# A change to a kernel

A Trainium2 kernel in raw Bass. Each change is traced through the code before it is run; then its result is given, and at the end why.

## The inputs

From the reference program:

~~~python
kernel_name = 'mk_xattn_seq_d2_seqx_r8_94ce6d'
~~~

The reference program's inputs, by name, type and shape:

~~~text
x: float32 [4, 256, 256]
ctx_2048: float32 [4, 256, 256]
mask_BxS2_bf1: bool [4, 256]
L0_xattn_Wq: float32 [256, 256]
L0_xattn_Wk: float32 [256, 256]
L0_xattn_Wv: float32 [256, 256]
L0_xattn_Wo: float32 [256, 256]
L0_xattn_ln_gamma: float32 [256]
L0_xattn_ln_beta: float32 [256]
L0_xattn_gate: float32 [1]
L1_xattn_ln1_scale: float32 [256]
L1_xattn_ln1_offset: float32 [256]
L1_xattn_wq1: float32 [256, 2048]
L1_xattn_bq1: float32 [2048]
L1_xattn_wk1: float32 [256, 2048]
L1_xattn_bk1: float32 [2048]
L1_xattn_wv1: float32 [256, 2048]
L1_xattn_bv1: float32 [2048]
L1_xattn_wo1: float32 [2048, 256]
L1_xattn_bo1: float32 [256]
L1_xattn_bias_k1: float32 [1, 1, 16, 128]
L1_xattn_bias_v1: float32 [1, 1, 16, 128]
L1_xattn_ln2_scale: float32 [256]
L1_xattn_ln2_offset: float32 [256]
L1_xattn_wq2: float32 [256, 2048]
L1_xattn_bq2: float32 [2048]
L1_xattn_wk2: float32 [256, 2048]
L1_xattn_bk2: float32 [2048]
L1_xattn_wv2: float32 [256, 2048]
L1_xattn_bv2: float32 [2048]
L1_xattn_wo2: float32 [2048, 256]
L1_xattn_bo2: float32 [256]
L1_xattn_bias_k2: float32 [1, 1, 16, 128]
L1_xattn_bias_v2: float32 [1, 1, 16, 128]
L1_xattn_ln_mlp_scale: float32 [256]
L1_xattn_ln_mlp_offset: float32 [256]
L1_xattn_w_fc1: float32 [256, 1024]
L1_xattn_b_fc1: float32 [1024]
L1_xattn_w_fc2: float32 [1024, 256]
L1_xattn_b_fc2: float32 [256]
~~~

## The kernel

This version passes the check below. Parts that the changes do not touch are left out, as marked.

~~~python
from contextlib import ExitStack
import numpy as np
import concourse.bass as bass
from concourse import mybir
from concourse.alu_op_type import AluOpType as ALU
ACT = mybir.ActivationFunctionType
F32 = mybir.dt.float32
F32R = mybir.dt.float32r
U8 = mybir.dt.uint8
AX_X = mybir.AxisListType.X
P = 128
BATCH, SEQ, HID = 4, 256, 256
KT = HID // P
ROWS = BATCH * SEQ
RT = ROWS // P
HEADS = 16
EPS = 1e-5
HD0 = HID // HEADS
HG0 = 4
NG0 = HEADS // HG0
SCALE0 = float(HD0) ** -0.5
LAYERS = 2
HD = 128
GH = 2
GROUPS = HEADS // GH
GW = GH * HD
SCALE = float(HD) ** -0.5
TOK = SEQ + 1
KW = SEQ + 2
BWR = HEADS + 2
STEPS = 16
# ... lines 32 to 38 left out
C_V, C_Q, C_K, C_SMALL, C_O, C_BV, C_END = 0, 512, 1024, 1536, 1542, 2054, 2054 + 2 * GH * BWR
C_LN, C_GATE, C_B1, C_MASK, C_COLS = 0, 16, 17, 25, 29
C0_Q, C0_K, C0_V, C0_O, C0_END = 0, 1024, 2048, 2560, 3584
def first_body(j):
    return isinstance(j, int) and j == 0
def build_program(nc, x_rows, x_t, ctx_rows, ctx_t, mask_rows, cols, ident_in, w0, wg, bo18, w2, b2, out):
    with ExitStack() as ctx:
        def sb(name, shape, dt=F32, on=ctx):
            return on.enter_context(nc.sbuf_tensor(name, shape, dt))
        def sem(name):
            return ctx.enter_context(nc.semaphore(name))
        bank = [ctx.enter_context(nc.psum_tensor(f"bank{i}", [P, 512], F32)) for i in range(8)]
        prm = sb("prm", [P, C_COLS])
        ident = sb("ident", [P, P])
        x = sb("x", [P, RT, HID])
        ctxH, ctxL = sb("ctxH", [P, KT, ROWS], F32R), sb("ctxL", [P, KT, ROWS], F32R)
        hH, hL = sb("hH", [P, KT, ROWS], F32R), sb("hL", [P, KT, ROWS], F32R)
        ln_st = sb("ln_st", [P, RT, 6])
        ln_mv = sb("ln_mv", [P, RT, 2])
        ln_sd = sb("ln_sd", [P, RT])
        ln_rs = sb("ln_rs", [P, RT])
# ... lines 60 to 65 stand in the diff
        sm = sb("sm", [P, 4, 2])
        rs = sb("rs", [P, 4, 2])
        l0 = ctx.enter_context(ExitStack())
        w0H, w0L = sb("w0H", [P, C0_END], F32R, l0), sb("w0L", [P, C0_END], F32R, l0)
        q0 = sb("q0", [P, NG0, ROWS], F32, l0)
        k0H, k0L = sb("k0H", [P, NG0, ROWS], F32R, l0), sb("k0L", [P, NG0, ROWS], F32R, l0)
        v0 = sb("v0", [P, RT, HID], F32, l0)
        mask8 = sb("mask8", [P, ROWS], U8, l0)
# ... lines 74 to 101 stand in the diff
        aH, aL = sb("aH", [P, 2, GH, 512], F32R, l1), sb("aL", [P, 2, GH, 512], F32R, l1)
        pr = sb("pr", [P, 2, 2, TOK], F32, l1)
        ptH, ptL = sb("ptH", [P, 2, 512], F32R, l1), sb("ptL", [P, 2, 512], F32R, l1)
        pb = sb("pb", [P, RT, BWR], F32, l1)
        pbT = sb("pbT", [BWR, ROWS], F32, l1)
        bo = sb("bo", [BWR, LAYERS, HID], F32, l1)
        bw = sb("bw", [BWR, HID], F32, l1)
# ... lines 109 to 112 left out
        d_prm, d_ident, d_crows, d_w0, d_xt, d_ct, d_x, d_mask = [
            sem(n) for n in ("d_prm", "d_ident", "d_crows", "d_w0", "d_xt", "d_ct", "d_x", "d_mask")]
        d_wa, d_wo, d_bo, d_w2, d_b2, d_out, d_w0q = [
            sem(n) for n in ("d_wa", "d_wo", "d_bo", "d_w2", "d_b2", "d_out", "d_w0q")]
        ln_stat, ln_agg, ln_sqrt, ln_rcp, ln_xn, ln_tr, ln_y_done, ln_hi, ln_lo = [
            sem(n) for n in ("ln_stat", "ln_agg", "ln_sqrt", "ln_rcp", "ln_xn", "ln_tr", "ln_y_done", "ln_hi", "ln_lo")]
        sp_hi, sp_lo, c_hi, c_lo = sem("sp_hi"), sem("sp_lo"), sem("c_hi"), sem("c_lo")
        mask_s, mask_ready, v0p_zero = sem("mask_s"), sem("mask_ready"), sem("v0p_zero")
        v0_cp = sem("v0_cp")
        gate_t = sem("gate_t")
        pj_mm, pj_hi, pj_lo = sem("pj_mm"), sem("pj_hi"), sem("pj_lo")
        vp_hi, vp_lo, mk_cp = sem("vp_hi"), sem("vp_lo"), sem("mk_cp")
        g_qm, g_s, g_max, g_exp, g_rs, g_norm = [
            sem(n) for n in ("g_qm", "g_s", "g_max", "g_exp", "g_rs", "g_norm")]
        g_t, g_pth, g_ptl, g_pv, g_ah, g_al, g_wo, g_add = [
            sem(n) for n in ("g_t", "g_pth", "g_ptl", "g_pv", "g_ah", "g_al", "g_wo", "g_add")]
        w_hi_b = sem("w_hi_b")
        w_hi, w_v, w_q, w_k, w_o, bv_d = sem("w_hi"), sem("w_v"), sem("w_q"), sem("w_k"), sem("w_o"), sem("bv_d")
        kb_cp, pb_ones = sem("kb_cp"), sem("pb_ones")
# ... lines 132 to 138 left out
        m_whi, m_w, m_xb, f1_mm, f1_gelu, f1_hi, f1_lo, f2_mm, f2_add = [
            sem(n) for n in ("m_whi", "m_w", "m_xb", "f1_mm", "f1_gelu", "f1_hi", "f1_lo", "f2_mm", "f2_add")]
        as_f32 = lambda ap: ap.bitcast(F32)
        def three_passes(pe, dst, lhs, rhs, first, last):
# ... lines 143 to 162 stand in the diff
            if last and k >= 14:
                return {14: (8, 9), 15: (10, 11), 17: (12, 13), 18: (14, 15)}.get(k, ())
            return () if first and k < WO_LAG else (k - WO_LAG,)
        def value_bank(j, m):
            return bank[2] if first_body(j) and m in (1, 3) else bank[6]
        def output_bank(m, last):
            return bank[4] if last and m >= 8 and m % 2 == 1 else bank[7]
# ... lines 170 to 183 stand in the diff
            sp.wait_ge(g_add, 2 * BATCH)
            sp.dma_start(bo[:, :, :], bo18).then_inc(d_bo, 16)
            sp.dma_start(w2raw[:, :], w2).then_inc(d_w2, 16)
            sp.dma_start(b2b[:, :], b2).then_inc(d_b2, 16)
            with sp.Fori(1, LAYERS * GROUPS + 1) as n:
                sp.wait_ge(w_k, n)
                sp.dma_start(stage[:, 0:C_O], wg[n, :, 0:C_O]).then_inc(d_wa, 16)
                sp.wait_ge(w_o, n)
                sp.dma_start(stage[:, C_O:C_END], wg[n, :, C_O:C_END]).then_inc(d_wo, 16)
            for r in range(RT):
                sp.wait_ge(f2_add, r + 1)
                sp.dma_start(out[r * P:(r + 1) * P, :], res[:, r, :]).then_inc(d_out, 16)
            sp.wait_ge(d_out, 16 * RT)
        @block.tensor
        def _(pe):
            def ln_transposes(n, half):
                pe.wait_ge(ln_xn, n * RT + 4 * half + 4)
                for kt in range(KT):
                    for i in range(4):
                        mm = pe.transpose(bank[2 * half + kt][:, i * P:(i + 1) * P], xn[:, 4 * half + i, kt * P:(kt + 1) * P],
# ... lines 204 to 238 stand in the diff
                    c = C0_V + kt * HID
                    r = slice(i * P, i * P + P)
                    mm = three_passes(pe, dst[:, 0:HID], (anH[:, kt, r], anL[:, kt, r]),
                                      (w0H[:, c:c + HID], w0L[:, c:c + HID]), kt == 0, kt == KT - 1)
                mm.then_inc(pj_mm, 1)
            pe.wait_ge(c_lo, 5)
            pe.wait_ge(pj_lo, 16)
            pe.wait_ge(v0_cp, 8)
            def gated_batch(b, first=False, last=False):
                for k in range(HEADS + (TAIL0 if last else 0)):
                    if k < HEADS:
# ... lines 250 to 252 left out
                        for qt in range(2):
                            lhs = q0m[:, k % 4, qt * P:(qt + 1) * P]
                            dst = bank[k % 2][:, qt * SEQ:(qt + 1) * SEQ]
                            pe.matmul(dst, lhs, k0H[:, k // HG0, bass.ds(b * SEQ, SEQ)], start=True, stop=False)
                            mm = pe.matmul(dst, lhs, k0L[:, k // HG0, bass.ds(b * SEQ, SEQ)], start=False, stop=True)
                        mm.then_inc(g_s, 1)
                    c = k + HEADS - WO_LAG0 if k < HEADS else k - WO_LAG0
                    if 0 <= c < 4 and (k >= HEADS or not first):
# ... lines 261 to 263 left out
                        for g in range(2 * half, 2 * half + 2):
                            q = slice(qt * P, (qt + 1) * P)
                            w = C0_O + g * HID
                            mm = three_passes(pe, bank[6 + qt][:, 0:HID], (a0H[:, g, q], a0L[:, g, q]),
                                              (w0H[:, w:w + HID], w0L[:, w:w + HID]), g == 0, g == NG0 - 1)
                        if half == 1:
                            mm.then_inc(g_wo, 1)
                    m = k - PV_LAG0
                    if (m >= 0 or not first) and m < HEADS:
                        n, head = b * HEADS + m, m % HEADS
                        g = head // HG0
                        if head % HG0 == 0:
                            pe.wait_ge(vp_lo, b * NG0 + m // HG0 + 1)
                            if not (first and m < 2 * HG0):
                                pe.wait_ge(g_al, b * NG0 + m // HG0 - 1)
# ... lines 279 to 285 stand in the diff
                        mm.then_inc(g_pv, 1)
                    m = k - T_LAG0
                    if (m >= 0 or not first) and m < HEADS:
                        n = b * HEADS + m
# ... lines 290 to 292 left out
                        for tt in range(2):
                            for qt in range(2):
                                mm = pe.transpose(bank[2 + m % 2][:, tt * SEQ + qt * P:tt * SEQ + (qt + 1) * P],
                                                  p0[:, m % 4, qt, tt * P:(tt + 1) * P], ident[:, :])
                        mm.then_inc(g_t, 1)
            gated_batch(0, first=True)
            with pe.Fori(1, BATCH - 1) as b:
                gated_batch(b)
            gated_batch(BATCH - 1, last=True)
# ... lines 302 to 308 stand in the diff
                    pe.wait_ge(w_v, L * GROUPS + j * 2 + m // 8 + 1)
                if not (first_body(j) and m < 2):
                    before = 1 if first_body(j) and m < 5 else 0
                    pe.wait_ge(v_lo, L * 64 + j * STEPS + m - before)
                r = slice((bp * 4 + m % 4) * P, (bp * 4 + m % 4 + 1) * P)
                for kt in range(KT):
                    mm = three_passes(pe, value_bank(j, m)[:, 0:GW], (ctxH[:, kt, r], ctxL[:, kt, r]),
                                      weights("v", slot, kt * GW, GW), kt == 0, kt == KT - 1)
                mm.then_inc(v_mm, 1)
            def project_qk(L, j, u, is_q):
                slot, bp, h = (u // 4) % 2, (u // 2) % 2, u % 2
                ready, free, done, to = (w_q, q_lo, q_mm, 4) if is_q else (w_k, k_lo, k_mm, 5)
                if is_q and u == 2 and first_body(j):
                    pe.wait_ge(ln_lo, (L + 1) * 4 + 4)
# ... lines 323 to 326 left out
                inH, inL = (hH, hL) if is_q else (ctxH, ctxL)
                r = slice(bp * 512, bp * 512 + 512)
                for kt in range(KT):
                    if is_q and u == 0 and first_body(j):
                        pe.wait_ge(ln_lo, (L + 1) * 4 + kt + 1)
                    mm = three_passes(pe, bank[to][:, :], weights("q" if is_q else "k", slot, kt * GW + h * HD, HD),
# ... lines 333 to 434 left out
            pe.wait_ge(c_lo, 9)
            with pe.Fori(0, LAYERS) as L:
# ... lines 437 to 443 left out
                body(L, 0, first=True)
                with pe.Fori(1, BODIES - 1) as j:
                    body(L, j)
                body(L, BODIES - 1, last=True)
# ... lines 448 to 454 stand in the diff
                    pe.wait_ge(f1_gelu, i - 1)
                for kt in range(KT):
                    if f == 0:
# ... lines 458 to 464 stand in the diff
            for r in range(RT):
                pe.wait_ge(f1_lo, (r // 4 + 1) * FT)
                if r >= 2:
                    pe.wait_ge(f2_add, r - 1)
                for f in range(FT):
                    q = slice(r * P, (r + 1) * P)
                    c = slice(f * HID, (f + 1) * HID)
                    mm = three_passes(pe, bank[6 + r % 2][:, 0:HID], (gH[:, f, q], gL[:, f, q]),
                                      (w2H[:, c], w2L[:, c]), f == 0, f == FT - 1)
                mm.then_inc(f2_mm, 1)
        @block.scalar
        def _(act):
            def load_table(func):
                act.activation(unread[:, :], prm[:, C_MASK:C_MASK + 1], func)
            def ln_sqrts(n, half):
                act.wait_ge(ln_agg, n * 4 + 2 * half + 2)
                h = slice(4 * half, 4 * half + 4)
                act.activation(ln_sd[:, h], ln_sd[:, h], ACT.Sqrt).then_inc(ln_sqrt, 1)
            def ln_his(n, half, kts=range(KT)):
                for kt in kts:
                    u = 2 * half + kt
                    act.wait_ge(ln_tr, n * 4 + u + 1)
                    if not (first_body(n) and half == 0):
                        act.wait_ge(ln_lo, n * 4 + u - 1)
                    act.nop(nofuse=True)
                    c = C_LN + n * 4 + kt
                    act.activation(ln_y[:, kt, :], bank[2 * half + kt][:, :], ACT.Identity, bias=prm[:, bass.ds(c + 2, 1)],
                                   scale=prm[:, bass.ds(c, 1)]).then_inc(ln_y_done, 1)
                    act.wait_ge(ln_y_done, n * 4 + u + 1)
                    dst = (anH if first_body(n) else hH)[:, kt, half * 512:half * 512 + 512]
                    act.activation(dst, ln_y[:, kt, :], ACT.Copy).then_inc(ln_hi, 1)
            def split_his(parts):
# ... lines 497 to 524 stand in the diff
                    if (m >= 0 or not first) and m < HEADS:
                        n = b * HEADS + m
                        act.wait_ge(g_t, n + 1)
                        if not (first and m < 2):
                            act.wait_ge(g_pv, n - 1)
                        act.activation(pt0H[:, m % 2, :], bank[2 + m % 2][:, :], ACT.Copy).then_inc(g_pth, 1)
                    if k < HEADS:
                        n = b * HEADS + k
                        act.wait_ge(g_max, n + 1)
                        if not (first and k < 4):
                            act.wait_ge(g_t, n - 3)
                        for qt in range(2):
                            e = act.activation(p0[:, k % 4, qt, :], s0[:, k % 2, qt, :], ACT.Exp,
                                               bias=nb[:, k % 4, qt:qt + 1], scale=-1.0,
                                               accum_out=sm[:, k % 4, qt:qt + 1])
                        e.then_inc(g_exp, 1)
                    m = k - PV_LAG0
                    if (m >= 0 or not first) and m < HEADS and m % HG0 == HG0 - 1:
                        g = m // HG0
                        act.wait_ge(g_pv, b * HEADS + m + 1)
                        act.activation(a0H[:, g % NG0, :], bank[4 + g % 2][:, 0:SEQ], ACT.Copy).then_inc(g_ah, 1)
                    if k % HG0 == 0 and k < HEADS and not (last and k == 12):
                        g = k // HG0 + 1
                        if not (first and g < NG0):
                            act.wait_ge(g_pv, b * HEADS + 4 * (g - NG0) + 4)
                        spread_v_hi(b + g // NG0, g % NG0)
# ... lines 551 to 556 left out
            def body(L, j, first=False, last=False):
                for k in range(STEPS + (TAIL if last else 0)):
                    if k < STEPS:
# ... lines 560 to 562 left out
                            act.wait_ge(s_pb, L * 64 + j * STEPS + k - 1)
                        for qt in range(2):
                            e = act.activation(pr[:, k % 2, qt, :], bank[qt][:, 0:TOK], ACT.Exp,
# ... lines 566 to 575 stand in the diff
                        act.activation(pbT[:, i * 512:(i + 1) * 512], bank[6][0:BWR, :], ACT.Copy).then_inc(pbt_cp, 1)
                    if (k >= 2 or not first) and k - 2 < STEPS:
                        m = k - 2
                        _, _, h, b = step(m)
                        act.wait_ge(pv_mm, L * 64 + j * STEPS + m + 1)
                        act.activation(aH[:, (m // 4) % 2, h, b * SEQ:(b + 1) * SEQ], bank[3][:, 0:SEQ],
                                       ACT.Copy).then_inc(a_hi, 1)
                    if (k >= 1 or not first) and k - 1 < STEPS:
                        m = k - 1
                        act.wait_ge(t_mm, L * 64 + j * STEPS + m + 1)
                        act.activation(ptH[:, m % 2, :], bank[2][:, :], ACT.Copy).then_inc(pt_hi, 1)
# ... lines 587 to 595 left out
            def project_qk_hi(L, j, u, is_q):
                g, h = (u // 4) % 2, u % 2
                if is_q:
                    act.wait_ge(q_mm, L * 32 + j * 8 + u + 1)
                    act.activation(qH[:, u % 2, :], bank[4][:, :], ACT.Identity,
                                   bias=small[:, g, h:h + 1]).then_inc(q_hi, 1)
                else:
                    act.wait_ge(k_mm, L * 32 + j * 8 + u + 1)
                    act.activation(kH[:, u % 2, :, 0:SEQ], bank[5][:, :].rearrange("p (b t) -> p b t", b=2),
                                   ACT.Identity, bias=small[:, g, 2 + h:3 + h]).then_inc(k_hi, 1)
            with act.Fori(0, LAYERS) as L:
# ... lines 607 to 610 left out
                project_qk_hi(L, 0, 0, False)
                project_v_hi(L, 0, 2)
                project_v_hi(L, 0, 3)
                load_table(ACT.Exp)
                project_qk_hi(L, 0, 0, True)
                body(L, 0, first=True)
# ... lines 617 to 626 stand in the diff
                if i >= 2:
                    act.wait_ge(f1_lo, i - 1)
                act.activation(gel[:, i % 2, :], bank[4 + i % 2][:, :], ACT.Gelu,
                               bias=prm[:, C_B1 + f:C_B1 + f + 1]).then_inc(f1_gelu, 1)
        @block.vector
        def _(dve):
            def ln_stats(n, r, src):
                dve.bn_stats(ln_st[:, r, :], src).then_inc(ln_stat, 1)
            def ln_vars(n, half):
                h = slice(4 * half, 4 * half + 4)
                dve.wait_ge(ln_stat, n * RT + 4 * half + 4)
# ... lines 638 to 643 left out
            def ln_norms(n, half, src):
# ... lines 645 to 648 left out
                for r in range(4 * half, 4 * half + 4):
                    dve.tensor_scalar(xn[:, r, :], src[:, r, :], ln_mv[:, r, 0:1], ln_rs[:, r:r + 1],
                                      ALU.subtract, ALU.mult).then_inc(ln_xn, 1)
            def ln_los(n, half, kts=range(KT)):
                H, Lo = (anH, anL) if first_body(n) else (hH, hL)
                for kt in kts:
                    dve.wait_ge(ln_hi, n * 4 + 2 * half + kt + 1)
                    r = slice(half * 512, half * 512 + 512)
                    dve.tensor_tensor(Lo[:, kt, r], ln_y[:, kt, :], as_f32(H[:, kt, r]),
                                      ALU.subtract).then_inc(ln_lo, 1)
            def split_los(parts, n0):
                for n, (what, c) in enumerate(parts):
# ... lines 661 to 666 stand in the diff
                for r in range(4 * half, 4 * half + 4):
                    ln_stats(0, r, c_rows[:, r, :])
# ... lines 669 to 702 stand in the diff
                dve.tensor_copy(maskc[:, :], maskb[:, bass.ds(b * SEQ, SEQ)]).then_inc(mk_cp, 1)
                dve.wait_ge(mk_cp, b + 1)
                for k in range(HEADS + (TAIL0 if last else 0)):
# ... lines 706 to 781 left out
            def body(L, j, first=False, last=False):
                for k in range(STEPS + (TAIL + 1 if last else 0)):
                    if k < STEPS:
# ... lines 785 to 789 left out
                        dve.tensor_scalar(nb[:, k % 2, :], mx[:, k % 2, :], -SCALE, None,
                                          ALU.mult).then_inc(s_nb, 1)
# ... lines 792 to 794 left out
                        add_output(L, j, m, last)
                    if last and k == 18:
                        ln_norms(L + 2, 0, x)
# ... lines 798 to 811 stand in the diff
                        dve.wait_ge(a_hi, L * 64 + j * STEPS + m + 1)
                        t = slice(b * SEQ, (b + 1) * SEQ)
                        dve.tensor_tensor(aL[:, (m // 4) % 2, h, t], bank[3][:, 0:SEQ],
                                          as_f32(aH[:, (m // 4) % 2, h, t]), ALU.subtract).then_inc(a_lo, 1)
                    if (k >= 1 or not first) and k - 1 < STEPS:
                        m = k - 1
                        dve.wait_ge(pt_hi, L * 64 + j * STEPS + m + 1)
                        dve.tensor_tensor(ptL[:, m % 2, :], bank[2][:, :], as_f32(ptH[:, m % 2, :]),
                                          ALU.subtract).then_inc(pt_lo, 1)
# ... lines 821 to 823 left out
            with dve.Fori(0, LAYERS) as L:
# ... lines 825 to 831 left out
                project_qk_lo(L, 0, 0, True)
                body(L, 0, first=True)
                with dve.Fori(1, BODIES - 1) as j:
# ... lines 835 to 848 stand in the diff
                dve.tensor_copy(gH[:, f, r], gel[:, i % 2, :]).then_inc(f1_hi, 1)
                dve.wait_ge(f1_hi, i + 1)
                dve.tensor_tensor(gL[:, f, r], gel[:, i % 2, :], as_f32(gH[:, f, r]), ALU.subtract).then_inc(f1_lo, 1)
            dve.wait_ge(m_xb, RT)
            for r in range(RT):
                dve.wait_ge(f2_mm, r + 1)
                dve.tensor_tensor(res[:, r, :], bank[6 + r % 2][:, 0:HID], x[:, r, :], ALU.add).then_inc(f2_add, 1)
        @block.gpsimd
        def _(pool):
            def split(src, hi, lo, count, hi_sem, lo_sem):
                pool.tensor_scalar(hi, src, 1.0, 1.0, ALU.mult, ALU.mult).then_inc(hi_sem, 1)
                pool.wait_ge(hi_sem, count)
                pool.nop(nofuse=True)
                return pool.tensor_tensor(lo, src, as_f32(hi), ALU.subtract).then_inc(lo_sem, 1)
            pool.wait_ge(d_w0, 16)
            pool.nop(nofuse=True)
            for i in range(5):
                c = slice(C0_K + i * 512, C0_K + (i + 1) * 512)
                split(w0raw[:, c], w0H[:, c], w0L[:, c], i + 1, c_hi, c_lo)
            pool.wait_ge(d_ct, 16)
            pool.nop(nofuse=True)
            for i in range(4):
# ... lines 871 to 883 stand in the diff
                                   ALU.mult).then_inc(g_qm, 1)
            def gated_batch(b, first=False, last=False):
                for k in range(HEADS + (1 if last else 0)):
                    if k < HEADS and not (last and k + 2 >= HEADS):
                        if not (first and k < 2):
                            pool.wait_ge(g_s, b * HEADS + k - 1)
                            pool.nop(nofuse=True)
                        masked_q(b + (k + 2) // HEADS, (k + 2) % HEADS)
                    m = k - 1
                    if m >= 0 or not first:
                        pool.wait_ge(g_rs, b * HEADS + m + 1)
                        pool.nop(nofuse=True)
                        for qt in range(2):
# ... lines 897 to 921 stand in the diff
                pool.tensor_tensor(bv[:, :], stage[:, C_BV:C_BV + GH * BWR], stage[:, C_BV + GH * BWR:C_END],
                                   ALU.subtract).then_inc(bv_d, 1)
# ... lines 924 to 930 stand in the diff
                pool.nop(nofuse=True)
                if not (first_body(j) and u < 2):
                    pool.wait_ge(s_mm, L * 64 + j * STEPS + 2 * (u - 1))
                pool.nop(nofuse=True)
                for dst, src in ((kH, kbH), (kL, kbL)):
                    t = pool.tensor_copy(dst[:, u % 2, :, SEQ:KW], as_r(src, g, h))
# ... lines 937 to 939 left out
            def body(L, j, first=False, last=False):
                for k in range(STEPS):
                    if k % 2 == 0 and not (last and k // 2 + 1 >= STEPS // 2):
                        key_bias(L, j, k // 2 + 1)
                    slot, bp, h, b = step(k)
# ... lines 945 to 953 left out
                    head = j * 4 + slot * 2 + h
                    pool.tensor_copy(pb[:, rt:rt + 2, bass.ds(head, 1)], pr[:, k % 2, :, SEQ:TOK]).then_inc(s_pb, 1)
                    g = k // 8
                    n = L * GROUPS + j * 2 + g + 1
                    if k % 8 == 0:
                        split_v(n, (g + 1) % 2)
                    if k % 8 == 1:
                        split_q(n, (g + 1) % 2)
                    if k % 8 == 2:
# ... lines 963 to 972 stand in the diff
                with pool.Fori(1, BODIES - 1) as j:
                    body(L, j)
                body(L, BODIES - 1, last=True)
            pool.wait_ge(d_w2, 16)
            pool.nop(nofuse=True)
# ... lines 978 to 983 left out
def _layout(i):
    f = {k: np.asarray(v) for k, v in i.items()}
    x_rows = f["x"].reshape(ROWS, HID)
    ctx_rows = f["ctx_2048"].reshape(ROWS, HID)
# ... lines 988 to 1002 left out
    w0 = np.ascontiguousarray(np.concatenate(
        [twice(f["L0_xattn_Wq"]), twice(f["L0_xattn_Wk"]), _by_partition(f["L0_xattn_Wv"].T), wo], axis=1))
# ... lines 1005 to 1052 left out
~~~

## The check

Each version is built for the chip and then run in the instruction-level simulator with its race detector on. The run must end, and the outputs must be finite and agree with the reference within bounds. A version can fail by a data race, a semaphore race, a deadlock, NaN or inf, wrong values, a read of memory that it has not written, or a refusal by the build. The simulator fills memory that was never written with NaN and refuses most reads of bytes that still belong to an earlier tile.

## Change 1, to the kernel above

~~~diff
--- before.py
+++ after.py
@@ -60,6 +60,14 @@
         xn = sb("xn", [P, RT, HID])
         ln_y = sb("ln_y", [P, 2, 512])
         stage = sb("stage", [P, C_END])
+        early = ctx.enter_context(ExitStack())
+        xt_raw, ct_raw = sb("xt_raw", [P, KT * ROWS], F32, early), sb("ct_raw", [P, KT * ROWS], F32, early)
+        early.close()
+        wH, wL = [sb("wH0", [P, 2048], F32R)], [sb("wL0", [P, 2048], F32R)]
+        small = sb("small", [P, 2, 6])
+        kbH, kbL = sb("kbH", [P, 2, GH], F32R), sb("kbL", [P, 2, GH], F32R)
+        bv = sb("bv", [P, GH * BWR])
+        bvH, bvL = sb("bvH", [P, 2, GH * BWR], F32R), sb("bvL", [P, 2, GH * BWR], F32R)
         unread = sb("unread", [P, 1])
         mx = sb("mx", [P, 2, 2])
         nb = sb("nb", [P, 4, 2])
@@ -74,28 +82,23 @@
         maskb = sb("maskb", [P, ROWS], F32, l0)
         maskc = sb("maskc", [P, SEQ], F32, l0)
         raws = l0.enter_context(ExitStack())
+        w0raw = sb("w0raw", [P, C0_END], F32, raws)
+        c_rows = sb("c_rows", [P, RT, HID], F32, raws)
         anH, anL = sb("anH", [P, KT, ROWS], F32R, raws), sb("anL", [P, KT, ROWS], F32R, raws)
-        w0raw = sb("w0raw", [P, C0_END], F32, raws)
-        xt_raw = sb("xt_raw", [P, KT * ROWS], F32, raws)
-        ct_raw = sb("ct_raw", [P, KT * ROWS], F32, raws)
-        c_rows = sb("c_rows", [P, RT, HID], F32, raws)
         raws.close()
-        v0p = sb("v0p", [P, 2, HEADS, P], F32R, l0)
-        a0H, a0L = sb("a0H", [P, NG0, SEQ], F32R, l0), sb("a0L", [P, NG0, SEQ], F32R, l0)
         q0m = sb("q0m", [P, 4, SEQ], F32R, l0)
         s0 = sb("s0", [P, 2, 2, SEQ], F32, l0)
         p0 = sb("p0", [P, 4, 2, SEQ], F32, l0)
+        a0H, a0L = sb("a0H", [P, NG0, SEQ], F32R, l0), sb("a0L", [P, NG0, SEQ], F32R, l0)
         pt0H, pt0L = sb("pt0H", [P, 2, 512], F32R, l0), sb("pt0L", [P, 2, 512], F32R, l0)
         l0.close()
+        v0p = [h[:, :, :].rearrange("p k (a c) -> p (k a) c", c=P) for h in (hH, hL)]
         w2raw = sb("w2raw", [P, FT * HID])
         w2H, w2L = sb("w2H", [P, FT * HID], F32R), sb("w2L", [P, FT * HID], F32R)
         b2b = sb("b2b", [P, HID])
-        wH, wL = sb("wH", [P, 2, 2048], F32R), sb("wL", [P, 2, 2048], F32R)
+        wH.append(sb("wH1", [P, 2048], F32R))
+        wL.append(sb("wL1", [P, 2048], F32R))
         l1 = ctx.enter_context(ExitStack())
-        small = sb("small", [P, 2, 6], F32, l1)
-        kbH, kbL = sb("kbH", [P, 2, GH], F32R, l1), sb("kbL", [P, 2, GH], F32R, l1)
-        bv = sb("bv", [P, GH * BWR], F32, l1)
-        bvH, bvL = sb("bvH", [P, 2, GH * BWR], F32R, l1), sb("bvL", [P, 2, GH * BWR], F32R, l1)
         qH, qL = sb("qH", [P, 2, 512], F32R, l1), sb("qL", [P, 2, 512], F32R, l1)
         kH, kL = sb("kH", [P, 2, 2, KW], F32R, l1), sb("kL", [P, 2, 2, KW], F32R, l1)
         vH, vL = sb("vH", [P, 2, 4, GW], F32R, l1), sb("vL", [P, 2, 4, GW], F32R, l1)
@@ -143,20 +146,21 @@
             pe.matmul(dst, lhs[0], rhs[0], start=first, stop=False)
             pe.matmul(dst, lhs[0], rhs[1], start=False, stop=False)
             return pe.matmul(dst, lhs[1], rhs[0], start=False, stop=last)
-        SPLITS = [("xt", c) for c in range(0, 2048, 512)] + [("w0", c) for c in range(C0_Q, C0_K, 512)]
-        N_SPLIT_Q = len(SPLITS)
+        SPLITS = [("xt", 0), ("xt", ROWS), ("w0", C0_Q), ("w0", C0_Q + 512), ("xt", 512), ("xt", ROWS + 512)]
         def split_aps(what, c):
             if what == "xt":
                 kt, r = divmod(c, ROWS)
                 return xt_raw[:, c:c + 512], hH[:, kt, r:r + 512], hL[:, kt, r:r + 512]
             return w0raw[:, c:c + 512], w0H[:, c:c + 512], w0L[:, c:c + 512]
-        def v0_part(b, g):
-            return v0[:, bass.ds(b * 2, 2), g * HG0 * HD0:(g + 1) * HG0 * HD0].rearrange(
-                "p t (j d) -> p t j d", j=HG0)
-        def v0p_part(g, lo):
-            v = v0p[:, :, g * HG0:(g + 1) * HG0, :].rearrange("p t j c -> p t (j c)")
-            c = lo * HD0
-            return bass.AP(tensor=v.tensor, offset=v.offset + c, ap=[list(v.ap[0]), list(v.ap[1]), [P + 2 * HD0, HG0], [1, HD0]])
+        def projected(i):
+            return bank[4 + i % 4 if i < 8 else (4 + i) % 8]
+        def v0_part(b, t, g):
+            return v0[:, bass.ds(b * 2 + t, 1), g * HG0 * HD0:(g + 1) * HG0 * HD0].rearrange(
+                "p t (j d) -> p (t j) d", j=HG0)
+        def v0p_part(t, g, lo):
+            v = v0p[t][:, g * HG0:(g + 1) * HG0, :]
+            return bass.AP(tensor=v.tensor, offset=v.offset + lo * HD0,
+                           ap=[list(v.ap[0]), [P + 2 * HD0, HG0], [1, HD0]])
         def step(k):
             return (k // 8) % 2, (k // 4) % 2, (k // 2) % 2, k % 2
         def outputs_at(k, first, last):
@@ -170,14 +174,14 @@
         block = ctx.enter_context(nc.Block())
         @block.sync
         def _(sp):
-            sp.dma_start(c_rows[:, :, :], ctx_rows.rearrange("(r p) c -> p r c", p=P)).then_inc(d_crows, 16)
+            sp.dma_start(xt_raw[:, :], x_t).then_inc(d_xt, 16)
+            sp.dma_start(w0raw[:, C0_Q:C0_K], w0[:, C0_Q:C0_K]).then_inc(d_w0q, 16)
+            sp.dma_start(mask8[:, :], mask_rows).then_inc(d_mask, 16)
             sp.dma_start(prm[:, :], cols).then_inc(d_prm, 16)
             sp.dma_start(ident[:, :], ident_in).then_inc(d_ident, 16)
-            sp.dma_start(xt_raw[:, :], x_t).then_inc(d_xt, 16)
-            sp.dma_start(w0raw[:, C0_Q:C0_K], w0[:, C0_Q:C0_K]).then_inc(d_w0q, 16)
+            sp.dma_start(c_rows[:, :, :], ctx_rows.rearrange("(r p) c -> p r c", p=P)).then_inc(d_crows, 16)
             sp.dma_start(w0raw[:, C0_K:C0_END], w0[:, C0_K:C0_END]).then_inc(d_w0, 16)
             sp.dma_start(ct_raw[:, :], ctx_t).then_inc(d_ct, 16)
-            sp.dma_start(mask8[:, :], mask_rows).then_inc(d_mask, 16)
             sp.dma_start(x[:, :, :], x_rows.rearrange("(r p) c -> p r c", p=P)).then_inc(d_x, 16)
             sp.dma_start(stage[:, 0:C_O], wg[0, :, 0:C_O]).then_inc(d_wa, 16)
             sp.dma_start(stage[:, C_O:C_END], wg[0, :, C_O:C_END]).then_inc(d_wo, 16)
@@ -204,35 +208,34 @@
                                           ident[:, :])
                     mm.then_inc(ln_tr, 1)
             def proj_bank(i):
-                if i >= 8:
+                if 4 <= i < 12:
+                    pe.wait_ge(pj_lo, i - 3)
+                elif 12 <= i < 16:
+                    pe.wait_ge(ln_y_done, i - 11)
+                elif i >= 16:
                     pe.wait_ge(pj_lo, i - 7)
-                elif i >= 4:
-                    pe.wait_ge(ln_y_done, i - 3)
-                return bank[(4 + i) % 8]
-            pe.wait_ge(d_ident, 16)
-            ln_transposes(0, 0)
-            ln_transposes(0, 1)
-            pe.wait_ge(sp_lo, N_SPLIT_Q)
-            for i in range(8):
-                g, half = divmod(i, 2)
+                return projected(i)
+            def project(i, c0, inH, inL):
+                half, g = divmod(i % 8, NG0)
                 dst = proj_bank(i)
                 for kt in range(KT):
-                    c = C0_Q + kt * 512 + g * P
+                    c = c0 + kt * 512 + g * P
                     r = slice(half * 512, half * 512 + 512)
                     mm = three_passes(pe, dst[:, :], (w0H[:, c:c + P], w0L[:, c:c + P]),
-                                      (hH[:, kt, r], hL[:, kt, r]), kt == 0, kt == KT - 1)
+                                      (inH[:, kt, r], inL[:, kt, r]), kt == 0, kt == KT - 1)
                 mm.then_inc(pj_mm, 1)
+            for half in range(2):
+                pe.wait_ge(sp_lo, 4 + 2 * half)
+                for g in range(NG0):
+                    project(half * NG0 + g, C0_Q, hH, hL)
+                if half == 0:
+                    pe.wait_ge(d_ident, 16)
+                ln_transposes(0, half)
             pe.wait_ge(c_lo, 3)
-            pe.wait_ge(ln_lo, 4)
-            for i in range(8):
-                g, half = divmod(i, 2)
-                dst = proj_bank(8 + i)
-                for kt in range(KT):
-                    c = C0_K + kt * 512 + g * P
-                    r = slice(half * 512, half * 512 + 512)
-                    mm = three_passes(pe, dst[:, :], (w0H[:, c:c + P], w0L[:, c:c + P]),
-                                      (anH[:, kt, r], anL[:, kt, r]), kt == 0, kt == KT - 1)
-                mm.then_inc(pj_mm, 1)
+            for half in range(2):
+                pe.wait_ge(ln_lo, 2 + 2 * half)
+                for g in range(NG0):
+                    project(8 + half * NG0 + g, C0_K, anH, anL)
             for i in range(RT):
                 dst = proj_bank(16 + i)
                 for kt in range(KT):
@@ -279,7 +282,7 @@
                         pe.wait_ge(g_ptl, n + 1)
                         for tt in range(2):
                             for i, src in enumerate((pt0H, pt0L)):
-                                mm = pe.matmul(bank[4 + g % 2][:, 0:SEQ], v0p[:, tt, head, :],
+                                mm = pe.matmul(bank[4 + g % 2][:, 0:SEQ], v0p[tt][:, head, :],
                                                src[:, head % 2, tt * SEQ:(tt + 1) * SEQ],
                                                start=(head % HG0 == 0 and tt == 0 and i == 0),
                                                stop=(head % HG0 == HG0 - 1 and tt == 1 and i == 1))
@@ -302,7 +305,7 @@
             pe.wait_ge(g_add, 2 * BATCH)
             def weights(part, slot, c, n):
                 o = {"v": 0, "q": 512, "k": 1024, "o": 1536}[part] + c
-                return wH[:, slot, o:o + n], wL[:, slot, o:o + n]
+                return wH[slot][:, o:o + n], wL[slot][:, o:o + n]
             def project_v(L, j, m):
                 slot, bp = (m // 8) % 2, (m // 4) % 2
                 if m % 8 == 0:
@@ -448,7 +451,7 @@
             ln_transposes(LAYERS + 1, 0)
             pe.wait_ge(w_o, LAYERS * GROUPS + 1)
             for i in range(2 * FT):
-                if i == 2:
+                if i == 4:
                     ln_transposes(LAYERS + 1, 1)
                 half, f = divmod(i, FT)
                 if i >= 2:
@@ -458,7 +461,7 @@
                         pe.wait_ge(ln_lo, (LAYERS + 1) * 4 + 2 * half + kt + 1)
                     c = slice(kt * FF + f * P, kt * FF + (f + 1) * P)
                     r = slice(half * 512, half * 512 + 512)
-                    mm = three_passes(pe, bank[4 + i % 2][:, :], (wH[:, 0, c], wL[:, 0, c]),
+                    mm = three_passes(pe, bank[4 + i % 2][:, :], (wH[0][:, c], wL[0][:, c]),
                                       (hH[:, kt, r], hL[:, kt, r]), kt == 0, kt == KT - 1)
                 mm.then_inc(f1_mm, 1)
             pe.wait_ge(m_w, 4)
@@ -497,28 +500,34 @@
                 for what, c in parts:
                     src, hi, _ = split_aps(what, c)
                     act.activation(hi, src, ACT.Copy).then_inc(sp_hi, 1)
-            act.wait_ge(d_prm, 16)
-            act.activation(prm[:, C_GATE:C_GATE + 1], prm[:, C_GATE:C_GATE + 1], ACT.Tanh).then_inc(gate_t, 1)
-            ln_sqrts(0, 0)
-            ln_sqrts(0, 1)
+            def project_hi(i):
+                act.wait_ge(pj_mm, i + 1)
+                half, g = divmod(i % 8, NG0)
+                dst = (q0 if i < 8 else k0H)[:, g, half * 512:half * 512 + 512]
+                act.activation(dst.bitcast(F32R), projected(i)[:, :], ACT.Copy).then_inc(pj_hi, 1)
             act.wait_ge(d_xt, 16)
             act.wait_ge(d_w0q, 16)
             split_his(SPLITS)
-            ln_his(0, 0)
-            ln_his(0, 1)
-            for i in range(24):
+            act.wait_ge(d_prm, 16)
+            ln_sqrts(0, 0)
+            ln_sqrts(0, 1)
+            act.activation(prm[:, C_GATE:C_GATE + 1], prm[:, C_GATE:C_GATE + 1], ACT.Tanh).then_inc(gate_t, 1)
+            for half in range(2):
+                for g in range(NG0):
+                    project_hi(half * NG0 + g)
+                ln_his(0, half)
+            for i in range(8, 16):
+                project_hi(i)
+            for i in range(16, 24):
                 act.wait_ge(pj_mm, i + 1)
-                src = bank[(4 + i) % 8]
-                if i < 16:
-                    g, half = divmod(i % 8, 2)
-                    dst = (q0 if i < 8 else k0H)[:, g, half * 512:half * 512 + 512]
-                    act.activation(dst.bitcast(F32R), src[:, :], ACT.Copy).then_inc(pj_hi, 1)
-                else:
-                    act.activation(v0[:, i - 16, :], src[:, 0:HID], ACT.Copy).then_inc(v0_cp, 1)
+                act.activation(v0[:, i - 16, :], projected(i)[:, 0:HID], ACT.Copy).then_inc(v0_cp, 1)
+            load_table(ACT.Exp)
             act.wait_ge(v0p_zero, 1)
             act.wait_ge(v0_cp, 8)
             def spread_v_hi(b, g):
-                act.activation(v0p_part(g, 0), v0_part(b, g), ACT.Copy).then_inc(vp_hi, 1)
+                for t in range(2):
+                    a = act.activation(v0p_part(t, g, 0), v0_part(b, t, g), ACT.Copy)
+                a.then_inc(vp_hi, 1)
             def gated_batch(b, first=False, last=False):
                 for k in range(HEADS + (TAIL0 if last else 0)):
                     m = k - T_LAG0
@@ -566,10 +575,10 @@
                                                bias=nb[:, k % 2, qt:qt + 1], scale=SCALE,
                                                accum_out=sm[:, k % 2, qt:qt + 1])
                         e.then_inc(s_exp, 1)
+                    if k < STEPS and not (last and k // 2 + 1 >= STEPS // 2):
+                        project_qk_hi(L, j, k // 2 + 1, k % 2 == 0)
                     if first and k < KT:
                         ln_his(L + 1, 1, (k,))
-                    if k < STEPS and not (last and k // 2 + 1 >= STEPS // 2):
-                        project_qk_hi(L, j, k // 2 + 1, k % 2 == 0)
                     if last and k in (13, 17):
                         i = (k - 13) // 4
                         act.wait_ge(pbt_mm, L * 2 + i + 1)
@@ -617,10 +626,10 @@
                 with act.Fori(1, BODIES - 1) as j:
                     body(L, j)
                 body(L, BODIES - 1, last=True)
+            ln_his(LAYERS + 1, 0)
             ln_sqrts(LAYERS + 1, 1)
-            ln_his(LAYERS + 1, 0)
             for i in range(2 * FT):
-                if i == 2:
+                if i == 4:
                     ln_his(LAYERS + 1, 1)
                 f = i % FT
                 act.wait_ge(f1_mm, i + 1)
@@ -661,6 +670,23 @@
                     src, hi, lo = split_aps(what, c)
                     dve.wait_ge(sp_hi, n0 + n + 1)
                     dve.tensor_tensor(lo, src, as_f32(hi), ALU.subtract).then_inc(sp_lo, 1)
+            def project_lo(i):
+                half, g = divmod(i % 8, NG0)
+                r = slice(half * 512, half * 512 + 512)
+                dve.wait_ge(pj_hi, i + 1)
+                if i < 8:
+                    dve.tensor_tensor(q0[64:P, g, r], projected(i)[64:P, :], q0[64:P, g, r],
+                                      ALU.subtract).then_inc(pj_lo, 1)
+                else:
+                    dve.tensor_tensor(k0L[:, g, r], projected(i)[:, :], as_f32(k0H[:, g, r]),
+                                      ALU.subtract).then_inc(pj_lo, 1)
+            split_los(SPLITS, 0)
+            dve.wait_ge(d_mask, 16)
+            dve.tensor_copy(maskb[:, :], mask8[:, :]).then_inc(mask_s, 1)
+            dve.wait_ge(mask_s, 1)
+            dve.tensor_scalar(maskb[:, :], maskb[:, :], 1.0, 3.0e38, ALU.subtract, ALU.mult).then_inc(mask_s, 1)
+            dve.wait_ge(mask_s, 2)
+            dve.tensor_scalar(maskb[:, :], maskb[:, :], 10.0, None, ALU.mult).then_inc(mask_ready, 1)
             dve.wait_ge(d_prm, 16)
             dve.wait_ge(d_crows, 16)
             for half in range(2):
@@ -669,34 +695,21 @@
                 ln_vars(0, half)
             ln_norms(0, 0, c_rows)
             ln_norms(0, 1, c_rows)
-            split_los(SPLITS, 0)
-            ln_los(0, 0)
-            ln_los(0, 1)
-            for i in range(16):
-                src = bank[(4 + i) % 8]
-                g, half = divmod(i % 8, 2)
-                r = slice(half * 512, half * 512 + 512)
-                dve.wait_ge(pj_hi, i + 1)
-                if i < 8:
-                    dve.tensor_tensor(q0[64:P, g, r], src[64:P, :], q0[64:P, g, r],
-                                      ALU.subtract).then_inc(pj_lo, 1)
-                else:
-                    dve.tensor_tensor(k0L[:, g, r], src[:, :], as_f32(k0H[:, g, r]),
-                                      ALU.subtract).then_inc(pj_lo, 1)
-            dve.wait_ge(d_mask, 16)
-            dve.tensor_copy(maskb[:, :], mask8[:, :]).then_inc(mask_s, 1)
-            dve.wait_ge(mask_s, 1)
-            dve.reciprocal(maskb[:, :], maskb[:, :]).then_inc(mask_s, 1)
-            dve.wait_ge(mask_s, 2)
-            dve.tensor_scalar(maskb[:, :], maskb[:, :], -1.0, 1.0, ALU.mult, ALU.add).then_inc(mask_ready, 1)
+            for half in range(2):
+                for g in range(NG0):
+                    project_lo(half * NG0 + g)
+                ln_los(0, half)
+            for i in range(8, 16):
+                project_lo(i)
             dve.wait_ge(mask_ready, 1)
             dve.wait_ge(d_x, 16)
             dve.wait_ge(gate_t, 1)
             dve.wait_ge(v0_cp, 8)
             def spread_v_lo(b, g):
                 dve.wait_ge(vp_hi, b * NG0 + g + 1)
-                dve.tensor_tensor(v0p_part(g, 1), v0_part(b, g), as_f32(v0p_part(g, 0)),
-                                  ALU.subtract).then_inc(vp_lo, 1)
+                for t in range(2):
+                    a = dve.tensor_tensor(v0p_part(t, g, 1), v0_part(b, t, g), as_f32(v0p_part(t, g, 0)), ALU.subtract)
+                a.then_inc(vp_lo, 1)
             def gated_batch(b, first=False, last=False):
                 if not first:
                     dve.wait_ge(g_max, b * HEADS)
@@ -798,14 +811,14 @@
                     if k < STEPS:
                         dve.wait_ge(s_exp, L * 64 + j * STEPS + k + 1)
                         dve.reciprocal(rs[:, k % 2, :], sm[:, k % 2, :]).then_inc(s_rs, 1)
-                    if first and k < KT:
-                        ln_los(L + 1, 1, (k,))
                     if k < STEPS and k % 8 == 0:
                         dve.wait_ge(bw_mm, L * GROUPS + j * 2 + k // 8 + 1)
                         other = bo[:, L, :] if first and k == 0 else bw[:, :]
                         dve.tensor_tensor(bw[:, :], bank[7][0:BWR, 0:HID], other, ALU.add).then_inc(bw_add, 1)
                     if k < STEPS and not (last and k // 2 + 1 >= STEPS // 2):
                         project_qk_lo(L, j, k // 2 + 1, k % 2 == 0)
+                    if first and k < KT:
+                        ln_los(L + 1, 1, (k,))
                     if (k >= 2 or not first) and k - 2 < STEPS:
                         m = k - 2
                         _, _, h, b = step(m)
@@ -835,14 +848,14 @@
                     body(L, j)
                 body(L, BODIES - 1, last=True)
                 ln_vars(L + 2, 1)
+            ln_los(LAYERS + 1, 0)
             ln_norms(LAYERS + 1, 1, x)
-            ln_los(LAYERS + 1, 0)
             dve.wait_ge(d_b2, 16)
             for i in range(2 * FT):
-                if i == 2:
+                if i == 4:
                     ln_los(LAYERS + 1, 1)
-                if 4 <= i < 4 + RT:
-                    dve.tensor_tensor(x[:, i - 4, :], x[:, i - 4, :], b2b[:, :], ALU.add).then_inc(m_xb, 1)
+                if 6 <= i < 6 + RT:
+                    dve.tensor_tensor(x[:, i - 6, :], x[:, i - 6, :], b2b[:, :], ALU.add).then_inc(m_xb, 1)
                 half, f = divmod(i, FT)
                 r = slice(half * 512, half * 512 + 512)
                 dve.wait_ge(f1_gelu, i + 1)
@@ -871,13 +884,11 @@
                 kt, r = divmod(i * 512, ROWS)
                 split(ct_raw[:, i * 512:(i + 1) * 512], ctxH[:, kt, r:r + 512], ctxL[:, kt, r:r + 512],
                       i + 6, c_hi, c_lo)
-            pool.wait_ge(sp_lo, N_SPLIT_Q)
-            pool.wait_ge(pj_mm, 24)
-            pool.wait_ge(c_lo, 9)
+            pool.wait_ge(pj_mm, 8)
             pool.nop(nofuse=True)
-            pool.memset(as_f32(v0p[:, :, :, :]), 0.0).then_inc(v0p_zero, 1)
-            pool.wait_ge(pj_lo, 8)
-            pool.nop(nofuse=True)
+            for t in range(2):
+                z = pool.memset(as_f32(v0p[t]), 0.0)
+            z.then_inc(v0p_zero, 1)
             def masked_q(b, k):
                 pool.tensor_tensor(q0m[:, k % 4, :], q0[:, k // HG0, bass.ds(b * SEQ, SEQ)],
                                    prm[:, C_MASK + k % HG0:C_MASK + k % HG0 + 1].to_broadcast([P, SEQ]),
@@ -897,25 +908,16 @@
                             t = pool.tensor_scalar(p0[:, m % 4, qt, :], p0[:, m % 4, qt, :], rs[:, m % 4, qt:qt + 1],
                                                    1.0, ALU.mult, ALU.mult)
                         t.then_inc(g_norm, 1)
-            masked_q(0, 0)
-            masked_q(0, 1)
-            gated_batch(0, first=True)
-            with pool.Fori(1, BATCH - 1) as b:
-                gated_batch(b)
-            gated_batch(BATCH - 1, last=True)
-            pool.wait_ge(g_add, 2 * BATCH)
-            pool.nop(nofuse=True)
-            pool.memset(pb[:, :, HEADS:BWR], 1.0).then_inc(pb_ones, 1)
             def split_v(n, g):
                 pool.wait_ge(d_wa, n * 16 + 16)
                 pool.nop(nofuse=True)
                 pool.tensor_copy(small[:, g, :], stage[:, C_SMALL:C_O])
                 split(stage[:, C_SMALL + 4:C_O], kbH[:, g, :], kbL[:, g, :], n * 6 + 1, w_hi, w_hi_b)
-                split(stage[:, C_V:C_Q], wH[:, g, 0:512], wL[:, g, 0:512], n * 6 + 2, w_hi, w_v)
+                split(stage[:, C_V:C_Q], wH[g][:, 0:512], wL[g][:, 0:512], n * 6 + 2, w_hi, w_v)
             def split_q(n, g):
-                split(stage[:, C_Q:C_K], wH[:, g, 512:1024], wL[:, g, 512:1024], n * 6 + 3, w_hi, w_q)
+                split(stage[:, C_Q:C_K], wH[g][:, 512:1024], wL[g][:, 512:1024], n * 6 + 3, w_hi, w_q)
             def split_k(n, g):
-                split(stage[:, C_K:C_SMALL], wH[:, g, 1024:1536], wL[:, g, 1024:1536], n * 6 + 4, w_hi, w_k)
+                split(stage[:, C_K:C_SMALL], wH[g][:, 1024:1536], wL[g][:, 1024:1536], n * 6 + 4, w_hi, w_k)
             def split_o(n, g):
                 pool.wait_ge(d_wo, n * 16 + 16)
                 pool.nop(nofuse=True)
@@ -924,7 +926,23 @@
                 pool.wait_ge(bv_d, n + 1)
                 pool.nop(nofuse=True)
                 split(bv[:, :], bvH[:, g, :], bvL[:, g, :], n * 6 + 5, w_hi, w_hi_b)
-                split(stage[:, C_O:C_BV], wH[:, g, 1536:2048], wL[:, g, 1536:2048], n * 6 + 6, w_hi, w_o)
+                split(stage[:, C_O:C_BV], wH[g][:, 1536:2048], wL[g][:, 1536:2048], n * 6 + 6, w_hi, w_o)
+            split_v(0, 0)
+            pool.wait_ge(sp_lo, 6)
+            pool.wait_ge(pj_lo, 8)
+            pool.nop(nofuse=True)
+            masked_q(0, 0)
+            masked_q(0, 1)
+            split_q(0, 0)
+            gated_batch(0, first=True)
+            with pool.Fori(1, BATCH - 1) as b:
+                gated_batch(b)
+            gated_batch(BATCH - 1, last=True)
+            split_k(0, 0)
+            split_o(0, 0)
+            pool.wait_ge(g_add, 2 * BATCH)
+            pool.nop(nofuse=True)
+            pool.memset(pb[:, :, HEADS:BWR], 1.0).then_inc(pb_ones, 1)
             def key_bias(L, j, u):
                 g, h = (u // 4) % 2, u % 2
                 pool.wait_ge(w_hi_b, L * GROUPS * 2 + j * 4 + (u // 4) * 2 + 1)
@@ -963,10 +981,6 @@
                         split_k(n, (g + 1) % 2)
                     if k % 8 == 6:
                         split_o(n, (g + 1) % 2)
-            split_v(0, 0)
-            split_q(0, 0)
-            split_k(0, 0)
-            split_o(0, 0)
             with pool.Fori(0, LAYERS) as L:
                 key_bias(L, 0, 0)
                 body(L, 0, first=True)
~~~

### Trace

1. Hunks in order.
   - Allocation: `xt_raw`/`ct_raw` go to stack `early`, closed before `wH0`, `wL0`, `small`, `kbH/L`, `bv`, `bvH/L`.
   - `raws` is reordered. `v0p` becomes two views of `hH`, `hL`. `wH1/wL1` take the old place of `wH/wL`.
   - Helpers: `SPLITS` reordered, `projected(i)` added, `v0_part`/`v0p_part` per `t`.
   - SP: DMA issue order.
   - PE: half-major projections, new bank waits, `v0p[tt]`, `wH[slot]`, final transposes at `i == 4`.
   - ACT: startup order, `load_table`, two spreads per increment, `project_qk_hi` before `ln_his`, final LN order.
   - DVE: the same reorderings, a new mask formula, the x+b2 add at 6..13.
   - Pool: waits before the memset, and group 0 weight splits moved around the gated batches.

2. Does it fit? Bytes per partition, each tensor rounded up to 32.
   - The base up to `stage` is 128+512+8192+16384+16384+192+64+32+32+8192+4096+8512 = 62720. `unread, mx, nb, sm, rs` add 160, giving 62880.
   - New in the base: 16384 for `wH0/wL0` and 64+64+160+576 = 864, giving 80128.
   - `l0` before `raws`: 28672+16384+32768+8192+1024+4096+1024 = 92160. `raws`: 14336+8192+16384 = 38912.
   - The peak is 211200, against about 212,800, so about 1,600 bytes remain.
   - The later phase: base 80128 plus w2 tensors, `b2b` and `wH1/wL1` (41984) leaves ample room for the printed `l1` tensors.

3. Who owns the `early` bytes? `xt_raw` (8192 B) lies exactly under `wH0`, and `ct_raw` under `wL0`; `small` begins past both.
   - The first overwrite is Pool's `split_v(0, 0)`, which stands before `pool.wait_ge(sp_lo, 6)`. Is it early? `pool.wait_ge(pj_mm, 8)` precedes it.
   - PE passes `pe.wait_ge(sp_lo, 4 + 2 * half)` = 6 before projections 4..7, so pj_mm 8 carries all six splits. Each low split followed its `sp_hi`. The ACT and DVE reads of `xt_raw` are finished.
   - `ct_raw` is read only by Pool. The low split of V comes later on that queue, lane-local, after waits on `w_hi` of later Pool instructions.

4. The `raws` overlay, in offsets.
   - w0raw 0..14336, c_rows ..22528, anH ..30720, anL ..38912.
   - q0m 0..4096, s0 ..8192, p0 ..16384, a0H ..20480, a0L ..24576, pt0H ..28672, pt0L ..32768.
   - `masked_q(0, 0)` now runs while PE may still project K and V. It touches only w0raw columns 0..1023, the Q part, and sp_lo 6 covers its readers.
   - s0 and p0 writes follow `g_s`. PE waited for `c_lo` 5 and `pj_lo` 16 before it, which covers w0raw and c_rows. pt0H/pt0L cover anH/anL and follow `g_t`, issued by PE after the V projections; PE completes in order.

5. `v0p` on `hH`/`hL`: 2×1024 = 16×128 elements, so the merge of k and a is linear.
   - The memset needs all Q reads done, and pj_mm 8 gives that. K and V projections read anH/anL, not hH.
   - In `v0p_part`, head j starts at 128j+32j+16·lo, so j=3, lo=1 ends at column 128 of its head. Both operands are [128,4,16].
   - `v0_part` merges a size-one `t` (stride 256) with `j` (stride 16). The strides do not chain, but a one-long dim has no second element. The Trainium skill does not say how the builder treats this; a small refusal risk stays.
   - One increment after two ACT or DVE writes is enough on a strict FIFO queue. For Pool, each core finishes its share of the first memset before that of the second.
   - When does LN 1 write hH again? `ln_his` waits `ln_tr`. The printed transposes use banks 0..3, which the gated batches occupy, so they should follow all PV matmuls; their exact lines are left out.

6. Projection banks: i=0..3 → 4..7, 4..7 → 4..7, 8..11 → 4..7, 12..15 → 0..3, 16..19 → 4..7, 20..23 → 0..3.
   - i=4 waits pj_lo 1 and i=8 waits 5, both the exact predecessors. i=12 waits ln_y_done 1, the reader of transpose bank 0; i=15 waits 4. i=16 waits pj_lo 9, i=20 waits 13. Each wait names the last reader.
   - The halves map alike on PE, ACT and DVE through `divmod(i % 8, NG0)`. sp_lo 4 covers xt 0, xt 1024 and both w0 pieces. For K, ln_lo 2 covers half 0.

7. Startup cycle? DVE: six low splits, mask, stats, norms, `project_lo` 0..3, `ln_los(0,0)`, 4..7, `ln_los(0,1)`. ACT: six high splits, both sqrts, `project_hi` 0..3, `ln_his(0,0)`, and so on. PE: 0..3, transposes 0, 4..7, transposes 1.
   - ACT's `ln_his(0,1)` needs ln_lo 1 and 2, which DVE gives after pj_hi 4 only. PE's projection 4 needs pj_lo 1. Every wait points backwards, so no cycle. Pool reaches pj_mm 8 without owing Q anything.

8. The mask: before, 1/1→1→0 and 1/0→inf→-inf. Now (1-1)·3e38 = 0, ·10 = 0; (0-1)·3e38 = -3e38, ·10 overflows fp32 to -inf. The same two values for a 0/1 mask, with no 0·inf. Waits 1 and 2 on `mask_s` order the in-place steps.

9. Weight splits: `w_hi` counts still rise 1..6 in the order kb, V, Q, K, bv, O. Destinations `wH[0]`, `kbH`, `bvH` now lie outside `l0`, so running before `g_add` 8 harms nothing. `pb`, still in `l1`, keeps its wait. SP refills `stage` only after w_k and w_o.

10. Reordered bodies: at k=0 ACT waits q_mm for u=1 and then does `ln_his` kt 0; at k=1 k_mm for u=1, then kt 1. PE needs the full ln_lo only at q u=2, used at k=2, after both. Would PE block on ln_y_done before projecting u=1? Lines 333 to 434 are left out; nothing printed shows it.

11. The final LN: n=3. ACT `ln_his(3,0)` needs ln_tr 13 and 14, from norms at k=18, with no need of half 1. DVE has done `ln_vars(3,1)` and then `ln_los(3,0)`, so ACT's sqrt and DVE's norms follow. At i=4 all three engines do half 1; PE first reads it at i=8. The x adds cover 6..13, eight of sixteen trips, after the norms that read x.

12. No fault follows from the printed lines. The riskiest access is the early write of `wH0` over `xt_raw`, closed by `pool.wait_ge(pj_mm, 8)` with PE's sp_lo 6. What remains is the size-one merge, the margin of about 1,600 bytes and the unseen PE body order. The forecast is a pass.

Verdict before the run: it passes the check (chance of passing: 82 in 100).

### Result

The version passed the check.

## Why change 1 passed

A near version failed with a data race:

~~~text
RaceCondition: Single-core race (core 0)
WRITE(q0m) without proper synchronization with prior op READ(anL) which is PE instruction #84, but this WRITE is only synchronized with PE instructions through #56.
Prior Instruction I-203 :  PE Matmult out=[dt.float32@bank7_set:[[512, 128], [1, 512]]] in=[dt.float32r@anL_set:[[2048, 128], [1, 512]], dt.float32r@w0H_set+1408:[[3584, 128], [1, 128]]] start_tensor_calc=False stop_tensor_calc=False tile_size=(128, 128) tile_position=(0, 0) 
[cut]
~~~

From that version to this one:

~~~diff
--- before.py
+++ after.py
@@ -83,12 +83,12 @@
         maskc = sb("maskc", [P, SEQ], F32, l0)
         raws = l0.enter_context(ExitStack())
-        anH, anL = sb("anH", [P, KT, ROWS], F32R, raws), sb("anL", [P, KT, ROWS], F32R, raws)
         w0raw = sb("w0raw", [P, C0_END], F32, raws)
         c_rows = sb("c_rows", [P, RT, HID], F32, raws)
+        anH, anL = sb("anH", [P, KT, ROWS], F32R, raws), sb("anL", [P, KT, ROWS], F32R, raws)
         raws.close()
-        a0H, a0L = sb("a0H", [P, NG0, SEQ], F32R, l0), sb("a0L", [P, NG0, SEQ], F32R, l0)
         q0m = sb("q0m", [P, 4, SEQ], F32R, l0)
         s0 = sb("s0", [P, 2, 2, SEQ], F32, l0)
         p0 = sb("p0", [P, 4, 2, SEQ], F32, l0)
+        a0H, a0L = sb("a0H", [P, NG0, SEQ], F32R, l0), sb("a0L", [P, NG0, SEQ], F32R, l0)
         pt0H, pt0L = sb("pt0H", [P, 2, 512], F32R, l0), sb("pt0L", [P, 2, 512], F32R, l0)
         l0.close()
@@ -929,4 +929,5 @@
                 split(stage[:, C_O:C_BV], wH[g][:, 1536:2048], wL[g][:, 1536:2048], n * 6 + 6, w_hi, w_o)
             split_v(0, 0)
+            pool.wait_ge(sp_lo, 6)
             pool.wait_ge(pj_lo, 8)
             pool.nop(nofuse=True)
~~~

The tightest place is the early `masked_q(0, 0)`. Pool now issues it after `pool.wait_ge(pj_lo, 8)`, not behind the removed `pool.wait_ge(pj_mm, 24)`, while PE may still run the K and V projections, which read `anH` and `anL`.

The order of allocation keeps it right. `raws` holds `w0raw` at 0..14336, `c_rows` to 22528, `anH` to 30720 and `anL` to 38912. `q0m` takes 0..4096, exactly the Q columns of `w0raw`. Their only readers are the startup splits, finished at `pool.wait_ge(sp_lo, 6)`.

In the near version `anL` lay at 8192..16384, and `a0H`, `a0L` came first, so `q0m` lay at 8192..12288, inside it. The message names that pair: WRITE(`q0m`) against READ(`anL`) by PE instruction #84, ordered only through #56. Moving the tensors removes the overlap. The added `sp_lo` wait names the readers of the new overlay. DVE raises `pj_lo` after `split_los(SPLITS, 0)`, so `pj_lo` 8 already follows those splits; whether the checker needs the extra wait is not run.

In the kernel before the change `anH` and `anL` also lay under the later buffers, and `pool.wait_ge(pj_mm, 24)` protected them.

The deciding rule comes from the code and the message: when one engine overwrites bytes that another engine reads, the overwrite needs a wait that covers the last reader. The pass settles nothing about the chip.

The trace in hindsight. The forecast was right. Step 4 decided it: its recounted offsets put `q0m` on the Q columns of `w0raw`, apart from `anL`. Step 12 ranked the write of `wH0` over `xt_raw` as riskiest, while the near run failed at `q0m`, a place that step 4 had closed. Step 4 lists the offsets of `a0H` and `a0L` but does not say what they cover or which wait guards them: they lie over `c_rows` and the start of `anH`, and `a0H` is written after `g_pv`. The result settles the doubts about the size-one merge in `v0_part`, the margin of about 1,600 bytes and the PE body order as far as the checker goes. Step 5 on the later write of `hH` and step 10 on the PE body rested on left-out lines.

To carry over. When a first write moves ahead of a wait for all projections, lay out the byte offsets of the overlaid buffers and check that the remaining waits cover the last reader of exactly those bytes. Reordering allocations inside an overlay can make or remove a race with no change to an instruction.
